# A change to a kernel

A Trainium2 kernel in raw Bass. Each change is traced through the code before it is run; then its result is given, and at the end why.

## The inputs

From the reference program:

~~~python
kernel_name = 'mk_hybrid_d1_jaxref_r8_3efc69'
~~~

The reference program's inputs, by name, type and shape:

~~~text
L0_attn_a_x: float32 [16, 256, 128]
L0_attn_a_Wq: float32 [128, 128]
L0_attn_a_bq: float32 [128]
L0_attn_a_Wk: float32 [128, 128]
L0_attn_a_bk: float32 [128]
L0_attn_a_Wv: float32 [128, 128]
L0_attn_a_bv: float32 [128]
L0_attn_a_Wo: float32 [128, 128]
L0_attn_a_bo: float32 [128]
L0_attn_a_nrope_freq: float32 [1]
L0_attn_b_attn_w: float32 [384, 128]
L0_attn_b_attn_b: float32 [384]
L0_attn_b_out_w: float32 [128, 128]
L0_attn_b_out_b: float32 [128]
L0_ffn_w1_w: float32 [512, 128]
L0_ffn_w1_s: float32 [512]
L0_ffn_w2_w: float32 [512, 128]
L0_ffn_w2_s: float32 [512]
L0_ffn_h1_w: float32 [512, 512]
L0_ffn_h1_s: float32 [512]
L0_ffn_h2_w: float32 [512, 512]
L0_ffn_h2_s: float32 [512]
L0_ffn_w3_w: float32 [128, 512]
L0_ffn_w3_s: float32 [128]
~~~

## The kernel

This version passes the check below. Parts that the changes do not touch are left out, as marked.

~~~python
from contextlib import ExitStack
import concourse.bass as bass
import numpy as np
from concourse import mybir
F32 = mybir.dt.float32
F32R = mybir.dt.float32r
BF16 = mybir.dt.bfloat16
I32 = mybir.dt.int32
ALU = mybir.AluOpType
ACT = mybir.ActivationFunctionType
AX = mybir.AxisListType
P = 128
# ... lines 13 to 15 left out
TILES = TOK // P
# ... lines 17 to 33 left out
COLS = {}
for _name, _n in (("s1", KC), ("s2", KC), ("h1s", KC), ("h2s", KC), ("b_content", 1), ("b_spatial", 1), ("b_swapped", 1),
                  ("bq_b", 1), ("bk_b", 1), ("freq", 1), ("exponent", 1), ("sign", 1), ("factor", 1), ("w3s", 1)):
    COLS[_name] = (sum(n for _, n in COLS.values()), _n)
N_COLS = sum(n for _, n in COLS.values())
# ... lines 39 to 43 left out
    def after(self, n):
        return Block(self.pair + (self.odd + n) // 2, (self.odd + n) % 2)
# ... lines 46 to 50 left out
def is_block(b, t):
    return isinstance(b.t, int) and b.t == t
def build(nc, io):
    ctx = ExitStack()
    with ctx:
# ... lines 56 to 60 left out
        banks5 = ctx.enter_context(nc.psum_tensor("banks5", [P, 5, 512], F32))
        banks = [banks5[:, i, :] for i in range(5)]
        banks3 = ctx.enter_context(nc.psum_tensor("banks3", [P, 3, 512], F32))
        X = sb("X", [P, B * T // P, E])
        ident = sb("ident", [P, P])
# ... lines 66 to 78 left out
        def col(name, i=0):
            at, _ = COLS[name]
# ... lines 81 to 97 left out
        def pool_constants(pool):
# ... lines 99 to 101 left out
            nc.gpsimd.memset(ident[:, :], 0.0).then_inc(s_const, 1)
            pool.wait_ge(s_const, 4)
            nc.gpsimd.affine_select(out=ident[:, :], in_=ident[:, :], compare_op=ALU.not_equal, fill=1.0,
                                    base=0, pattern=[[-1, P]], channel_multiplier=1).then_inc(s_const, 1)
        CONSTANTS = 5
        class Norm:
# ... lines 108 to 115 left out
            def dve(self, dve, b, first):
                self.dve_stats(dve, b)
                self.dve_apply(dve, b, first)
# ... lines 119 to 125 left out
            def dve_apply(self, dve, b, first):
                t = b.t
                dve.wait_ge(self.rstd, t + 1)
                if not first:
# ... lines 130 to 133 left out
            def pool_apply(self, pool, b):
                t = b.t
                pool.wait_ge(self.rstd, t + 1)
                wait(pool, self.read, t)
# ... lines 138 to 159 left out
            def pe(self, pe, b, bank):
                pe.wait_ge(self.xn, TILES * (b.t + 1))
                for s in range(TILES):
                    last = nc.tensor.transpose(bank[:, s * P:(s + 1) * P], xn[:, s, :], ident[:, :])
# ... lines 164 to 166 left out
        def mm(out, lhsT, rhs, start=True, stop=True):
            return nc.tensor.matmul(out, lhsT, rhs, start=start, stop=stop)
        def project(bank, w, xT):
            return mm(bank[:, :], w, xT)
        def token_major(bank, xT, w):
            for s in range(TILES):
                last = mm(bank[:, s * P:(s + 1) * P], xT[:, s * P:(s + 1) * P], w)
# ... lines 174 to 176 left out
        def wait(engine, semaphore, value):
            if not isinstance(value, int) or value > 0:
                engine.wait_ge(semaphore, value)
        LAST = BLOCKS - 1
        FIRST_BLOCK, SECOND_BLOCK = Block(0, 0), Block(0, 1)
# ... lines 182 to 202 left out
        def pool_b_constants(pool):
            nc.gpsimd.memset(constant_rows[:, :, :], 0.0).then_inc(s_cr, 1)
            nc.gpsimd.memset(ident_b[:, :], 0.0).then_inc(s_cp, 1)
            nc.gpsimd.memset(mask[:, :, :], 0.0).then_inc(s_cp, 1)
            pool.wait_ge(s_cr, 1)
            nc.gpsimd.memset(constant_rows[0:1, 1, :], 1.0).then_inc(s_cr, 1)
            pool.wait_ge(s_cp, 2)
            nc.gpsimd.affine_select(out=ident_b[:, :], in_=ident_b[:, :], compare_op=ALU.not_equal, fill=1.0,
                                    base=0, pattern=[[-1, P]], channel_multiplier=1).then_inc(s_cp, 1)
            nc.gpsimd.affine_select(out=mask[:, 0:3:2, :], in_=mask[:, 0:3:2, :], compare_op=ALU.is_ge, fill=MASKED,
                                    base=0, pattern=[[0, 2], [-1, P]], channel_multiplier=1).then_inc(s_cp, 1)
# ... lines 214 to 220 left out
        def attention_a(link):
# ... lines 222 to 245 left out
            o_bank = banks3[:, 2, :]
# ... lines 247 to 256 left out
            s_v = sem("a_v_product")
            s_st = sem("a_rope_straight")
            s_tu = sem("a_rope_turned")
# ... lines 260 to 264 left out
            s_vr = sem("a_v_ready")
# ... lines 266 to 272 left out
            s_oc = sem("a_outputs_copied")
            s_y = sem("a_projected")
            s_bo = sem("a_bias_added_to_x")
            s_half = sem("a_x_updated_by_first_head")
            s_done = sem("a_x_updated")
            def sp_program(sp):
                sp.dma_start(wA[:, :, :], io["wA"].rearrange("p (w e) -> p w e", e=E)).then_inc(s_w, 16)
                sp.dma_start(X[:, TILES:2 * TILES, :], x_dram[:, TILES:2 * TILES, :]).then_inc(s_x1, 16)
                sp.dma_start(rows[:, :, :], io["rows"].rearrange("p (r e) -> p r e", e=E)).then_inc(s_in, 16)
                for n in (FIRST_BLOCK, SECOND_BLOCK):
                    ffn["sp_piece"](sp, n, True)
                sp.dma_start(X[:, 2 * TILES:, :], x_dram[:, 2 * TILES:, :]).then_inc(s_x2, 16)
                blocks = [Block(i // 2, i % 2) for i in range(BLOCKS)]
                for n in blocks:
                    sp_moves(sp, n)
                    if n.t >= 1:
                        for piece in blocks[2:4] if n.t == 1 else blocks[n.t + 2:n.t + 3]:
                            ffn["sp_piece"](sp, piece, False)
# ... lines 291 to 296 stand in the diff
                sp.wait_ge(s_co, t + 1)
                for i, to in enumerate((qT, kT)):
                    sp.dma_start(to[n.odd][0:P:2, :], content[HALF_P * i:HALF_P * (i + 1), :]).then_inc(s_mc, 16)
                sp.wait_ge(s_ro, t + 1)
                for i, to in enumerate((qT, kT)):
                    sp.dma_start(to[n.odd][1:P:2, :], spatial[HALF_P * i:HALF_P * (i + 1), :]).then_inc(s_ms, 16)
            def pool_tables(pool):
                nc.gpsimd.iota(posi[:, :], pattern=[[1, T]], base=0, channel_multiplier=0).then_inc(s_tab, 1)
                pool.wait_ge(s_cols, 16)
                pool.wait_ge(s_tabd, 3)
                nc.gpsimd.tensor_tensor(tcol[:, 3:4], tcol[:, 2:3], col("exponent"), ALU.pow).then_inc(s_tab, 1)
            def act_tables(act):
                act.wait_ge(s_cols, 16)
                nc.scalar.activation(tcol[:, 0:1], col("freq"), ACT.Exp, scale=-1.0).then_inc(s_taba, 1)
                act.wait_ge(s_tabd, 6)
                nc.scalar.activation(tab[1][:, :], tab[0][:, :], ACT.Sin).then_inc(s_taba, 1)
                nc.scalar.activation(tab[2][:, :], tab[3][:, :], ACT.Sin).then_inc(s_taba, 1)
            def dve_tables(dve):
# ... lines 315 to 323 left out
            def dve_angles(dve):
                dve.wait_ge(s_tab, 2)
                nc.vector.tensor_copy(tab[1][:, :], posi[:, :]).then_inc(s_tabd, 1)
                dve.wait_ge(s_tabd, 4)
                nc.vector.tensor_scalar(tab[2][:, :], tab[1][:, :], tcol[:, 3:4], float(ANGLE_STEP / 2),
                                        ALU.mult, ALU.mult).then_inc(s_tabd, 1)
                dve.wait_ge(s_tabd, 5)
                nc.vector.tensor_scalar_min(tab[0][:, :], tab[2][:, :], BELOW_PI)
                nc.vector.tensor_scalar(tab[3][:, :], tab[2][:, :], -1.0, float(np.pi / 2),
                                        ALU.mult, ALU.add).then_inc(s_tabd, 1)
            def dve_products(dve):
                dve.wait_ge(s_taba, 3)
                dve.wait_ge(s_cols, 16)
                nc.vector.tensor_tensor(tab[0][:, :], tab[1][:, :], tab[2][:, :], ALU.mult).then_inc(s_tabd, 1)
                nc.vector.tensor_tensor(tab[3][:, :], tab[1][:, :], tab[1][:, :], ALU.mult).then_inc(s_tabd, 1)
                dve.wait_ge(s_tabd, 8)
                nc.vector.tensor_scalar(S[:, :], tab[0][:, :], col("sign"), 2.0, ALU.mult, ALU.mult).then_inc(s_tr, 1)
                nc.vector.tensor_scalar(tab[1][:, :], tab[3][:, :], col("factor"), -2.0,
# ... lines 342 to 349 stand in the diff
                project(misc, wA[:, W_SWAPPED, :], xnT[n.odd][:, :]).then_inc(s_wr, 1)
            def pe_content(pe, n):
                wait(pe, s_co, n.t)
                project(content_bank, wA[:, W_CONTENT, :], xnT[n.odd][:, :]).then_inc(s_wc, 1)
# ... lines 354 to 361 stand in the diff
                    pe.wait_ge(s_mc, 16 * MOVES * (b.t + 1))
                    pe.wait_ge(s_ms, 16 * MOVES * (b.t + 1))
                wait(pe, s_ex, UNITS * b.t + HA * s)
                for qt in range(2):
                    for h in range(HA):
                        at = slice(DA * h, DA * (h + 1))
                        last = mm(score[:, h, qt * T:(qt + 1) * T],
                                  qT[b.odd][at, s * T + qt * P:s * T + (qt + 1) * P],
                                  kT[b.odd][at, s * T:(s + 1) * T])
                last.then_inc(s_sc, 1)
            def pe_probT(pe, b, s, h):
                pe.wait_ge(s_ex, UNITS * b.t + HA * s + h + 1)
                wait(pe, s_pc[h], SEQS * b.t + s)
                for kc in range(2):
                    for qt in range(2):
                        last = nc.tensor.transpose(pT_bank[h][:, kc * T + qt * P:kc * T + (qt + 1) * P],
                                                   prob[s][:, h, qt, kc * P:(kc + 1) * P], ident[:, :])
                last.then_inc(s_pt[h], 1)
            def pe_pv(pe, b, s):
                for h in range(HA):
                    pe.wait_ge(s_pc[h], SEQS * b.t + s + 1)
                if s == 0:
                    wait(pe, s_oc, b.t)
                    pe.wait_ge(s_vr, b.t + 1)
                for kc in range(2):
                    for h in range(HA):
                        at = slice(DA * h, DA * (h + 1))
                        last = mm(o_bank[at, s * T:(s + 1) * T], v[b.odd][:, 2 * s + kc, at], probT[h][:, kc, :],
                                  start=kc == 0, stop=kc == 1)
                last.then_inc(s_pv, 1)
            def pe_out(pe, b, bank0=content_bank, bank1=spatial_bank):
                pe.wait_ge(s_oc, b.t + 1)
                for s in range(TILES):
                    for h, bank in enumerate((bank0, bank1)):
                        at = slice(DA * h, DA * (h + 1))
                        last = mm(bank[:, s * P:(s + 1) * P], oT[at, s * P:(s + 1) * P], wA[at, WO, :])
                last.then_inc(s_y, 1)
            def pe_body(pe, b, before, one, two):
                n1, n2 = b.after(1), b.after(2)
                nxt = link["next"]
                pe_scores(pe, b, 1)
                for h in range(HA):
                    pe_probT(pe, b, 0, h)
                if one:
                    pe_v(pe, n1)
                pe_pv(pe, b, 0)
                if not two:
                    pe.wait_ge(s_vr, BLOCKS)
                    ffn["pe_total"](pe)
                if before:
                    pe.wait_ge(s_co, b.t + 2)
                    pe.wait_ge(s_st, b.t + 2)
                    pe_out(pe, b.after(-1))
                if not two:
                    pe.wait_ge(ffn["s_flag"], 1)
                    nxt["pe_T"](pe, FIRST_BLOCK, misc)
                if one:
                    pe_scores(pe, n1, 0)
                if two:
                    pe_T(pe, n2)
                for h in range(HA):
                    pe_probT(pe, b, 1, h)
                if two:
                    pe_swapped(pe, n2)
                    if before:
                        pe.wait_ge(s_half, b.t)
                    pe_content(pe, n2)
                    if before:
                        pe.wait_ge(s_done, b.t)
                    pe_spatial(pe, n2)
# ... lines 432 to 449 stand in the diff
            def pe_last(pe, parts):
                nxt = link["next"]
                before_last = LAST_BLOCK.after(-1)
                pe_pv(pe, before_last, 1)
                pe.wait_ge(s_half, BLOCKS - 2)
                nxt["pe_gate"](pe, FIRST_BLOCK, 0, parts)
                pe_scores(pe, LAST_BLOCK, 1)
                pe.wait_ge(s_done, BLOCKS - 2)
                nxt["pe_T"](pe, SECOND_BLOCK)
                for h in range(HA):
                    pe_probT(pe, LAST_BLOCK, 0, h)
                pe_pv(pe, LAST_BLOCK, 0)
                pe_out(pe, before_last, pT_bank[0], pT_bank[1])
                pe.wait_ge(s_ex, UNITS * BLOCKS)
                nxt["pe_gate"](pe, FIRST_BLOCK, 1, parts)
                nxt["pe_gate"](pe, FIRST_BLOCK, 2, parts)
                pe.wait_ge(s_done, BLOCKS - 1)
                for h in range(HA):
# ... lines 468 to 471 left out
                pe_out(pe, LAST_BLOCK, o_bank, spatial_bank)
# ... lines 473 to 477 left out
            def act_content(act, n):
                act.wait_ge(s_wc, n.t + 1)
                wait(act, s_mc, 16 * MOVES * n.t)
                nc.scalar.activation(content[:, :], content_bank[:, :], ACT.Identity, bias=b_content[:, :],
                                     scale=col("factor")).then_inc(s_co, 1)
            def act_exp(act, b, s):
                act.wait_ge(s_nm, SEQS * b.t + s + 1)
                wait(act, s_in_, b.t - 1)
                for h in range(HA):
                    wait(act, s_pt[h], SEQS * (b.t - 1) + s + 1)
# ... lines 488 to 492 left out
            def act_probT(act, b, s, h):
                act.wait_ge(s_pt[h], SEQS * b.t + s + 1)
                wait(act, s_pv, SEQS * b.t + s)
                nc.scalar.activation(probT[h][:, :, :], pT_bank[h][:, :].rearrange("p (k q) -> p k q", k=2),
                                     ACT.Copy).then_inc(s_pc[h], 1)
            def act_out(act, b):
                act.wait_ge(s_pv, SEQS * (b.t + 1))
                wait(act, s_y, b.t)
                nc.scalar.activation(oT[:, :], o_bank[:, :], ACT.Copy).then_inc(s_oc, 1)
            def act_body(act, b, before, one, two):
                n1, n2 = b.after(1), b.after(2)
# ... lines 504 to 506 left out
                if two and not is_block(b, 0):
                    ffn["beside"]["act"](act, n2)
                for h in range(HA):
                    act_probT(act, b, 0, h)
                act_exp(act, b, 1)
                if two:
                    norm.act_apply(act, n2)
                    act_xT(act, n2)
                else:
                    nxt["act_xhi"](act, FIRST_BLOCK, misc)
                for h in range(HA):
                    act_probT(act, b, 1, h)
                if one:
                    act_exp(act, n1, 0)
                if two:
                    act_content(act, n2)
                if is_block(b, 0):
                    ffn["beside"]["act"](act, n2)
            def act_program(act):
                act_xT(act, FIRST_BLOCK)
                nc.scalar.preload_act_table(ACT.Exp)
# ... lines 528 to 537 stand in the diff
                nxt["act_tanh"](act, FIRST_BLOCK, 0)
                act_out(act, LAST_BLOCK.after(-1))
                nxt["act_xhi"](act, SECOND_BLOCK)
                for h in range(HA):
                    act_probT(act, LAST_BLOCK, 0, h)
                act_exp(act, LAST_BLOCK, 1)
                nxt["act_hhi"](act, FIRST_BLOCK, 0)
                nxt["act_tanh"](act, FIRST_BLOCK, 1)
                nxt["act_tanh"](act, FIRST_BLOCK, 2)
                for h in range(HA):
                    act_probT(act, LAST_BLOCK, 1, h)
                nxt["act_hhi"](act, FIRST_BLOCK, 1)
                nxt["act_tanh"](act, FIRST_BLOCK, 3)
                nxt["act_hhi"](act, FIRST_BLOCK, 2)
                act_out(act, LAST_BLOCK)
                nxt["act_hhi"](act, FIRST_BLOCK, 3)
            def as_seqs(ap):
                return ap.rearrange("p (s t) -> p s t", s=SEQS)
            def dve_swapped(dve, n):
                dve.wait_ge(s_wr, n.t + 1)
                wait(dve, s_ro, n.t)
                nc.vector.scalar_tensor_tensor(
                    out=as_seqs(turned[:, :]), in0=as_seqs(misc[:, :]), scalar=col("b_swapped"),
                    in1=S[:, :].unsqueeze(1).to_broadcast([P, SEQS, T]), op0=ALU.add, op1=ALU.mult).then_inc(s_tu, 1)
            def dve_spatial(dve, n):
                dve.wait_ge(s_ws, n.t + 1)
                wait(dve, s_ro, n.t)
                nc.vector.scalar_tensor_tensor(
                    out=as_seqs(straight[:, :]), in0=as_seqs(spatial_bank[:, :]), scalar=col("b_spatial"),
                    in1=C[:, :].unsqueeze(1).to_broadcast([P, SEQS, T]), op0=ALU.add, op1=ALU.mult).then_inc(s_st, 1)
            def dve_v(dve, n):
                dve.wait_ge(s_v, n.t + 1)
                nc.vector.tensor_tensor(v[n.odd][:, :, :], tiles_of(misc), row4("bv"), ALU.add).then_inc(s_vr, 1)
            def dve_max(dve, b, s):
                dve.wait_ge(s_sc, SEQS * b.t + s + 1)
                wait(dve, s_ex, UNITS * (b.t - 1) + HA * (s + 1))
                nc.vector.reduce_max(nm[s][:, :, :], score[:, :, :].rearrange("p h (q k) -> p h q k", q=2),
                                     AX.X, negate=True).then_inc(s_nm, 1)
            def dve_inverse(dve, b):
                dve.wait_ge(s_ex, UNITS * (b.t + 1))
                nc.vector.reciprocal(inv[b.odd][:, :, :, :], total[b.odd][:, :, :, :]).then_inc(s_in_, 1)
            def dve_update(dve, b, h, bank):
                dve.wait_ge(s_y, b.t + 1)
                dve.wait_ge(s_in_, b.t + 1)
                dve.wait_ge(s_half if h else s_bo, b.t + 1)
                for s in range(TILES):
                    x = X[:, bass.ds(TILES * b.t + s, 1), :]
                    last = nc.vector.scalar_tensor_tensor(
                        out=x, in0=tiles_of(bank)[:, s:s + 1, :], scalar=inv[b.odd][:, s // 2, h, s % 2:s % 2 + 1],
                        in1=x, op0=ALU.mult, op1=ALU.add)
                last.then_inc(s_done if h else s_half, 1)
            def dve_body(dve, b, before, one, two):
                n1, n2 = b.after(1), b.after(2)
                nxt = link["next"]
                if not two:
                    return dve_sixth(dve, b)
                norm.dve_stats(dve, n2)
                dve_max(dve, b, 1)
# ... lines 596 to 613 stand in the diff
                nxt = link["next"]
                dve_max(dve, b, 1)
                ffn["beside"]["dve"](dve, LAST_BLOCK)
                ffn["dve_total"](dve)
                dve_v(dve, LAST_BLOCK)
                ffn["dve_flag"](dve)
                dve.wait_ge(nxt["norm"].xn, TILES)
                nxt["norm"].dve_stats(dve, SECOND_BLOCK)
                dve_inverse(dve, b.after(-1))
                dve_update(dve, b.after(-1), 0, content_bank)
                nxt["dve_xlo"](dve, FIRST_BLOCK, misc)
                dve_max(dve, LAST_BLOCK, 0)
                dve_update(dve, b.after(-1), 1, spatial_bank)
            def dve_program(dve):
                b0, b1 = Block(0, 0), Block(0, 1)
                dve.wait_ge(s_x0, 16)
# ... lines 630 to 648 stand in the diff
                nxt = link["next"]
                dve_max(dve, LAST_BLOCK, 1)
                dve_inverse(dve, LAST_BLOCK.after(-1))
                nxt["dve_gate"](dve, b0, 0, hi=False)
                nxt["dve_xlo"](dve, b1)
                for h in range(HA):
                    dve_update(dve, LAST_BLOCK.after(-1), h, pT_bank[h])
                for c in range(1, KC):
                    nxt["dve_gate"](dve, b0, c, hi=False)
                dve_inverse(dve, LAST_BLOCK)
                dve_update(dve, LAST_BLOCK, 0, o_bank)
                dve_update(dve, LAST_BLOCK, 1, spatial_bank)
            def dve_tail(dve, c):
                pass
            def pool_rope(pool, n):
                pool.wait_ge(s_st, n.t + 1)
                pool.wait_ge(s_tu, n.t + 1)
                wait(pool, s_ms, 16 * MOVES * n.t)
                nc.gpsimd.tensor_tensor(spatial[:, :], straight[:, :], turned[:, :], ALU.add).then_inc(s_ro, 1)
            def pool_body(pool, b, before, one, two):
                if two:
                    norm.pool(pool, b.after(2), True)
                    norm.pool_shift(pool, b.after(2))
                else:
                    after = link["next"]["norm"]
                    pool.wait_ge(norm.read, BLOCKS)
                    after.pool_apply(pool, FIRST_BLOCK)
# ... lines 676 to 686 stand in the diff
                    ffn["beside"]["pool"](pool, b.after(2))
                if is_block(b, LAST - 2):
                    link["next"]["norm"].pool(pool, FIRST_BLOCK)
# ... lines 690 to 699 stand in the diff
                nxt = link["next"]
                pool.wait_ge(s_nm, SEQS * BLOCKS)
                nc.gpsimd.tensor_tensor(xblk(LAST), xblk(LAST), row4("bo"), ALU.add).then_inc(s_bo, 1)
                for c in range(KC):
                    nxt["pool_hlo"](pool, b0, c)
            return Stage(done=s_done, sp=sp_program, act_tables=act_tables, act=act_program, dve_tables=dve_tables,
                         dve=dve_program, dve_tail=dve_tail, pool_tables=pool_tables, pool=pool_program, pe=pe_program,
                         pe_last=pe_last, pe_tail=pe_tail, act_tail=lambda act, c: None, pool_tail=lambda pool, c: None)
        ffn = {}
        GENERAL = ((0, 0), (0, 1), (1, 0))
        WHOLE = ((0, 0), (0, 1))
        def ffn_weights():
            whi = sb("whi", [P, WCOLS], F32R)
            wlo = sb("wlo", [P, WCOLS], F32R)
            piece = 704
            stage = sb("w_stage", [P, 2, piece])
            s_w = [sem(f"f_weights_loaded{i}") for i in range(2)]
# ... lines 717 to 741 left out
            def dve_piece(dve, b):
                dve.wait_ge(s_lo, b.t + 1)
                wait(dve, s_sm, b.t)
# ... lines 745 to 747 left out
            def dve_scales(dve):
# ... lines 749 to 760 left out
            def pe_total(pe):
                pe.wait_ge(s_cnt, 1)
                pe.wait_ge(s_sc, 3)
                mm(banks[1][0:1, 0:1], some_row[:, :], ones[:, :]).then_inc(s_all, 1)
            ffn["beside"] = {"act": act_piece, "dve": dve_piece, "pool": pool_piece}
            ffn.update(flag=flag, s_flag=s_flag, whi=whi, wlo=wlo, s_lo=s_lo, n=n, sc=sc, s_sc=s_sc)
            at = 0
            for name, k, m in (("w1", 1, HID), ("w2", 1, HID), ("h1", KC, HID), ("h2", KC, HID), ("w3", KC, E)):
                ffn[name] = [w[:, at:at + k * m].rearrange("p (k m) -> p k m", k=k) for w in (whi, wlo)]
                at += k * m
            ffn.update(dve_total=dve_total, dve_flag=dve_flag, pe_total=pe_total, dve_scales=dve_scales, sp_piece=sp_piece)
        def feed_forward(layer, link):
# ... lines 773 to 778 left out
            th, uu, hf, gf, yT, sc = (ffn[k] for k in ("th", "u", "hf", "gf", "yT", "sc"))
# ... lines 780 to 800 left out
            def product(out, w, x, kcs, sl, parts):
                terms = [(w[i][:, kc, sl], x[j][kc]) for kc in range(kcs) for i, j in parts]
                for n, (l, r) in enumerate(terms):
                    last = mm(out, l, r, start=n == 0, stop=n == len(terms) - 1)
                return last
            def pe_gate(pe, n, c, parts, pair=None):
# ... lines 807 to 814 left out
                elif c >= 2:
                    pe.wait_ge(s_hf[c % 2], 2 * t + c // 2)
                sl = slice(c * P, (c + 1) * P)
                product(a_bank[slot][:, :], ffn["w1"], x, 1, sl, parts)
                product(b_bank[slot][:, :], ffn["w2"], x, 1, sl, parts).then_inc(s_ab, 1)
            def pe_hidden(pe, b, second, parts, beside=None):
                t = b.t
                x = (g1hi, g1lo) if second else (hhi[b.odd], hlo[b.odd])
                w = ffn["h2" if second else "h1"]
                ready = s_glo if second else s_hlo
                for c in range(KC):
                    pe.wait_ge(s_ghi[c % 2], 4 * t + 2 * second + c // 2)
                    for kc in range(KC):
                        if c == 0:
                            pe.wait_ge(ready[kc % 2], (4 * t if second else 2 * t) + kc // 2 + 1)
                        for n, (i, j) in enumerate(parts):
                            last = mm(z_bank[c % 2], w[i][:, kc, c * P:(c + 1) * P], x[j][:, kc, :],
                                      start=kc == 0 and n == 0, stop=kc == KC - 1 and n == len(parts) - 1)
                    last.then_inc(s_z, 1)
                    if beside:
                        beside(c)
            def pe_down(pe, b, parts):
                t = b.t
                for kc in range(KC):
                    pe.wait_ge(s_glo[kc % 2], 4 * t + 2 + kc // 2 + 1)
                    for n, (i, j) in enumerate(parts):
                        last = mm(y_bank, ffn["w3"][i][:, kc, :], (g2hi, g2lo)[j][:, kc, :],
                                  start=kc == 0 and n == 0, stop=kc == KC - 1 and n == len(parts) - 1)
                last.then_inc(s_y, 1)
            def pe_yT(pe, b):
                pe.wait_ge(s_ys, b.t + 1)
                for s in range(TILES):
                    last = nc.tensor.transpose(y_bank[:, s * P:(s + 1) * P], yT[:, s * P:(s + 1) * P], ident[:, :])
                last.then_inc(s_yt, 1)
            def pe_T(pe, n, bank=t_bank):
                norm.pe(pe, n, bank)
            def pe_blocks(pe, parts):
                prev, nxt = link["prev"], link["next"]
                def body(pe, b, before, one, two):
                    n1, n2 = b.after(1), b.after(2)
                    def beside_first(c):
                        if one:
                            pe_gate(pe, n1, c, parts)
                        if is_block(b, 0):
                            prev["pe_tail"](pe, "first", c)
                        if nxt:
                            nxt["pe_front"](pe, b, "first", c)
                    def beside_second(c):
                        if before and c == 0:
                            pe_yT(pe, b.after(-1))
                        if two and c == 2:
                            pe_T(pe, n2)
# ... lines 867 to 904 left out
            def act_body(act, b, before, one, two):
                nxt = link["next"]
                n1, n2 = b.after(1), b.after(2)
                for c in range(KC):
                    act_gelu(act, b, False, c)
                    if one:
                        act_tanh(act, n1, c)
                    if nxt:
                        nxt["act_front"](act, b, "first", c)
# ... lines 914 to 921 left out
            def act_down(act, b):
                act.wait_ge(s_y, b.t + 1)
                wait(act, s_yt, b.t)
# ... lines 925 to 957 left out
            def dve_body(dve, b, before, one, two):
                prev, nxt = link["prev"], link["next"]
                n1, n2 = b.after(1), b.after(2)
                for c in range(KC):
                    if nxt:
                        nxt["dve_front"](dve, b, "first", c)
                    if one:
                        dve_gate(dve, n1, c)
# ... lines 966 to 1004 left out
            def pool_body(pool, b, before, one, two):
                prev, nxt = link["prev"], link["next"]
                for c in range(KC):
                    pool_glo(pool, b, False, c)
                    for gate in GATES_BEHIND[c]:
                        if gate == KC - 1 and is_block(b, 0):
                            prev["pool_tail"](pool, "first")
# ... lines 1012 to 1015 left out
                    if nxt:
                        nxt["pool_front"](pool, b, "first", c)
# ... lines 1018 to 1028 left out
            return Stage(done=s_done, norm=norm, products=s_z, hi_written=s_ghi, gates_read=s_hf, split_written=s_xlo,
                         pe_T=pe_T, pe_gate=pe_gate, pe_blocks=pe_blocks, pe_tail=pe_tail, act_xhi=act_xhi,
                         act_tanh=act_tanh, act=act_program, act_tail=act_tail, act_hhi=act_hhi, dve_xlo=dve_xlo, dve_gate=dve_gate, dve_hlo=dve_hlo,
                         dve=dve_program, dve_tail=dve_tail, dve_down=dve_down, pool_hlo=pool_hlo, pool=pool_program)
        def attention_b(link):
# ... lines 1034 to 1053 left out
            o_bank = banks3[:, 2, :]
# ... lines 1055 to 1058 left out
            s_hi, s_lo, s_vr = sem("b_hi_ready"), sem("b_lo_ready"), sem("b_v_ready")
            s_st = [sem(f"b_rows_stored{i}") for i in range(2)]
            s_ld = [[sem(f"b_rows_loaded{half}_{i}") for i in range(2)] for half in range(HALVES)]
# ... lines 1062 to 1066 left out
            s_ml = [[sem(f"b_max_rows_loaded{half}_{i}") for i in range(2)] for half in range(HALVES)]
# ... lines 1068 to 1096 left out
            def pe_T(pe, n):
                norm.pe(pe, n, misc)
# ... lines 1099 to 1104 left out
            def pe_v(pe, n, tiles=range(TILES)):
                for s in tiles:
                    last = mm(misc[:, s * P:(s + 1) * P], xnT[n.odd][:, s * P:(s + 1) * P], wB[:, WV, :])
                if s == TILES - 1:
                    last.then_inc(s_v, 1)
# ... lines 1110 to 1112 left out
            def pe_first(pe, m, n, pairs):
# ... lines 1114 to 1118 left out
                for p in pairs:
                    wait(pe, s_red, UNITS * m.t + PAIRS * n - p)
                for qt, into in ((1, slice(P, 3 * P)), (0, slice(0, P))):
                    for p in pairs:
                        for j in (2 * p, 2 * p + 1):
                            mm(first_pass[:, j, into], q[rows_of(j), g, at + qt * P:at + (qt + 1) * P],
                               k[rows_of(j), g, at:at + (qt + 1) * P], start=qt == 1, stop=False)
                for p in pairs:
                    for j in (2 * p, 2 * p + 1):
                        out = first_pass[:, j, 0:3 * P].rearrange("p (c k) -> p c k", c=3)
                        last = mm(out[:, 0:3:2, :], ident_b[:, :], mask[:, 0:3:2, :], start=False, stop=True)
                    last.then_inc(s_p1, 1)
            def pe_maxT(pe, m, half):
                pe.wait_ge(s_mx, 2 * (HALVES * m.t + half + 1))
                for s in range(SEQS):
                    for qt in range(2):
                        tile = 2 * s + qt
                        last = nc.tensor.transpose(misc[0:2 * GROUPS, tile * P:(tile + 1) * P],
                                                   mx[half][:, s, qt, :, :], ident[:, :])
# ... lines 1138 to 1140 left out
            def pe_second(pe, b, n, p):
# ... lines 1142 to 1146 left out
                else:
                    wait(pe, s_ex, UNITS * b.t + PAIRS * n + p)
# ... lines 1149 to 1151 left out
                for i, j in heads:
                    out = banks2[:, i, 0:3 * P].rearrange("p (c q) -> p c q", c=3)
                    mm(out[:, 0:3:2, :], ks[b.odd][rows_of(j), g, at:at + P], qs[b.odd][rows_of(j), g, at:at + T])
                for i, j in heads:
                    last = mm(banks2[:, i, P:2 * P], ks[b.odd][rows_of(j), g, at + P:at + T],
                              qs[b.odd][rows_of(j), g, at + P:at + T])
                last.then_inc(s_p2, 1)
            def pe_values(pe, b, n):
# ... lines 1160 to 1163 left out
                if s == 0:
                    wait(pe, s_oc, GROUPS * b.t + g)
                if n == 0:
                    pe.wait_ge(s_vr, b.t + 1)
                for kc in range(2):
                    for j in range(GROUPS):
                        pr = prob[n % 2][:, j // 2, :, j % 2, :]
                        last = mm(o_bank[QUART * j:QUART * j + REP, s * T + kc * P:(s + 1) * T],
# ... lines 1172 to 1174 left out
            def pe_values_in_parts(pe, b, n):
# ... lines 1176 to 1178 left out
                for p, done in ((0, s_pv0), (1, s_pv)):
                    pe.wait_ge(s_ms, UNITS * b.t + PAIRS * n + p + 1)
                    for kc in range(2):
                        for j in (2 * p, 2 * p + 1):
                            pr = prob[n % 2][:, p, :, j % 2, :]
                            last = mm(o_bank[QUART * j:QUART * j + REP, s * T + kc * P:(s + 1) * T],
# ... lines 1185 to 1187 left out
            def pe_step(pe, b, n, before, one, two, parts=None):
                prev, nxt = link["prev"], link["next"]
                n1, n2 = b.after(1), b.after(2)
# ... lines 1191 to 1196 left out
                if one:
                    pe_first(pe, n1, n, (1,))
# ... lines 1199 to 1203 left out
                if one:
                    pe_first(pe, n1, n, (0,))
                if is_block(b, 0) and n == 1:
                    pe.wait_ge(prev["done"], BLOCKS)
                if not one and n > 2:
                    if n == 3:
                        pe.wait_ge(nxt["split_written"], 1)
                    for _ in range(2):
                        mm(misc[:, :], ident_b[:, :], mask[:, :, :].rearrange("p g k -> p (g k)"))
                if n:
                    pe_values(pe, b, n - 1)
                elif before:
# ... lines 1216 to 1221 left out
                if not one and n == T_AT:
                    pe.wait_ge(s_nm, HALVES * BLOCKS)
                    nxt["pe_T"](pe, FIRST_BLOCK)
                if not one and n in GATE_AT:
                    nxt["pe_gate"](pe, FIRST_BLOCK, GATE_AT[n], parts, HEAD_PAIR)
            def pe_between(pe, b, n, before, two):
                n1, n2 = b.after(1), b.after(2)
# ... lines 1229 to 1231 left out
                if two and n == T_AT:
                    pe.wait_ge(s_nm, HALVES * (b.t + 1))
                    pe_T(pe, n2)
# ... lines 1235 to 1238 left out
                if n == V_AT:
# ... lines 1240 to 1243 left out
                    pe_v(pe, n1, range(TILES // 2))
                if n == V_AT + 1:
                    pe_v(pe, n1, range(TILES // 2, TILES))
                if n == MAX0_AT:
                    pe.wait_ge(s_vr, b.t + 2)
                    pe_maxT(pe, n1, 0)
# ... lines 1250 to 1257 left out
            def pe_front(pe, b, at, c):
                if is_block(b, LAST - 1):
                    if at == "first" and c == 1:
                        pe.wait_ge(s_wB, 16)
                        pe.wait_ge(link["prev"]["split_written"], BLOCKS)
                        pe_T(pe, FIRST_BLOCK)
                    if at == "first" and c == 2:
                        pe_q(pe, FIRST_BLOCK)
                    if at == "first" and c == 3:
                        pe_k(pe, FIRST_BLOCK)
                    if at == "second" and c == 0:
                        pe.wait_ge(s_lo, 2)
                        pe_v(pe, FIRST_BLOCK)
                    if at == "second" and c == 2:
                        pe.wait_ge(s_vr, 1)
                        pe_T(pe, SECOND_BLOCK)
                    if at == "second" and c == 3:
                        pe_q(pe, SECOND_BLOCK)
                if is_block(b, LAST) and (at, c) == ("first", 0):
                    pe_k(pe, SECOND_BLOCK)
                if is_block(b, LAST):
                    if at == "first" and c == 0:
# ... lines 1280 to 1282 left out
                    pe_first(pe, FIRST_BLOCK, c if at == "first" else HALF + c, (1, 0))
# ... lines 1284 to 1291 left out
            def pe_last(pe, parts):
# ... lines 1293 to 1298 left out
                nxt["pe_T"](pe, SECOND_BLOCK)
            def pe_tail(pe, at, c):
                if (at, c) == ("second", KC - 1):
                    pe.wait_ge(s_oc, GROUPS * BLOCKS)
                    pe_out(pe, LAST_BLOCK, o_bank)
# ... lines 1304 to 1306 left out
            def act_hi(act, n, k):
                act.wait_ge(s_k if k else s_q, n.t + 1)
                wait(act, s_st[1 - n.odd], STORES * (n.pair + n.odd))
                nc.scalar.activation(split["k_hi" if k else "q_hi"][:, :], misc[:, :], ACT.Identity,
                                     bias=col("bk_b" if k else "bq_b")).then_inc(s_hi, 1)
            def act_exp(act, b, n, p):
# ... lines 1313 to 1315 left out
                elif p == 0:
                    wait(act, s_pv, STEPS * b.t + n - 1)
# ... lines 1318 to 1320 left out
            def act_out(act, b, g):
                act.wait_ge(s_pv, STEPS * b.t + SEQS * (g + 1))
                if g == 0:
                    wait(act, s_os, 16 * b.t)
                nc.scalar.activation(o_sb[:, g, :], o_bank[:, :], ACT.Copy).then_inc(s_oc, 1)
            def act_max(act, m, half):
                act.wait_ge(s_mt, HALVES * m.t + half + 1)
                wait(act, s_ml[half][1 - m.odd], 16 * (m.pair + m.odd))
# ... lines 1329 to 1334 left out
            def act_body(act, b, before, one, two):
                prev, nxt = link["prev"], link["next"]
                n1, n2 = b.after(1), b.after(2)
                for n in range(STEPS):
# ... lines 1339 to 1349 left out
                    if one and n == MAX0_AT:
                        act_max(act, n1, 0)
# ... lines 1352 to 1354 left out
                    if one and n == MAX0_AT:
                        act_max_rows(act, n1, 0)
# ... lines 1357 to 1369 left out
                if not one:
                    act_out(act, b, GROUPS - 1)
                    nxt["act_tanh"](act, FIRST_BLOCK, KC - 1, HEAD_PAIR)
                    nxt["act_xhi"](act, SECOND_BLOCK)
            def act_front(act, b, at, c):
                if is_block(b, LAST - 1):
                    n, c0 = (FIRST_BLOCK, 1) if at == "first" else (SECOND_BLOCK, 2)
# ... lines 1377 to 1380 left out
                if is_block(b, LAST) and (at, c) == ("first", 0):
                    act_hi(act, SECOND_BLOCK, 1)
# ... lines 1383 to 1396 left out
            def dve_v(dve, n):
                dve.wait_ge(s_v, n.t + 1)
                nc.vector.tensor_tensor(
                    va[n.odd][:, :, :, 0:DB], misc[:, :].rearrange("p (s h d) -> p s h d", s=TILES, h=HB),
                    row4("bv_b").rearrange("p s (h d) -> p s h d", h=HB), ALU.add).then_inc(s_vr, 1)
# ... lines 1402 to 1408 left out
            def dve_max(dve, m, half):
                dve.wait_ge(s_red, UNITS * m.t + UNITS // HALVES * (half + 1))
                wait(dve, s_mt, HALVES * (m.t - 1) + half + 1)
                part = seg[:, 2 * half:2 * half + 2, :, :, :]
                nc.vector.tensor_copy(mx[half][:, :, 0, :, :].rearrange("p s j g -> p g s j"),
                                      part[:, :, :, :, 0]).then_inc(s_mx, 1)
                nc.vector.tensor_tensor(mx[half][:, :, 1, :, :].rearrange("p s j g -> p g s j"),
                                        part[:, :, :, :, 1], part[:, :, :, :, 2], ALU.max).then_inc(s_mx, 1)
# ... lines 1417 to 1423 left out
            def dve_body(dve, b, before, one, two):
                prev, nxt = link["prev"], link["next"]
                n1, n2 = b.after(1), b.after(2)
                three = two and not is_block(b, LAST - 2)
                dve_max(dve, b, 1)
                for n in range(STEPS):
                    if is_block(b, 0) and n == 0:
                        norm.dve_stats(dve, n2)
                    elif two and n == 0:
# ... lines 1433 to 1435 left out
                    if one:
                        dve_first(dve, n1, n, (1,))
# ... lines 1438 to 1441 left out
                    if one and n == V_AT + 1:
                        dve_v(dve, n1)
                    if one and before and n == OUT_AT:
                        dve_down(dve, b.after(-1))
                    if one:
                        dve_first(dve, n1, n, (0,))
# ... lines 1448 to 1451 left out
                    if one and n == MAX0_AT - 2:
                        dve_max(dve, n1, 0)
# ... lines 1454 to 1458 left out
                    if not one and n == T_AT:
                        nxt["dve_xlo"](dve, FIRST_BLOCK)
                        nxt["norm"].dve_stats(dve, SECOND_BLOCK)
# ... lines 1462 to 1466 left out
                if not one:
                    nxt["norm"].dve_apply(dve, SECOND_BLOCK, False)
# ... lines 1469 to 1471 left out
                    nxt["dve_xlo"](dve, SECOND_BLOCK)
            def dve_front(dve, b, at, c):
# ... lines 1474 to 1479 left out
                if is_block(b, LAST - 1) and at == "first" and c == 3:
                    dve_lo(dve, FIRST_BLOCK, 0)
                    norm.dve_stats(dve, SECOND_BLOCK)
                if is_block(b, LAST - 1) and at == "between":
                    dve_lo(dve, FIRST_BLOCK, 1)
                if is_block(b, LAST - 1) and at == "second":
                    norm.dve_apply(dve, SECOND_BLOCK, False)
                    dve_v(dve, FIRST_BLOCK)
                    nc.vector.memset(va[1][:, :, :, DB:], 1.0).then_inc(s_c, 1)
                    dve_lo(dve, SECOND_BLOCK, 0)
                if is_block(b, LAST) and (at, c) == ("first", 0):
                    dve_lo(dve, SECOND_BLOCK, 1)
                if is_block(b, LAST) and at == "first":
                    dve_first(dve, FIRST_BLOCK, c, (1, 0))
                    if c == KC - 1:
                        dve_max(dve, FIRST_BLOCK, 0)
# ... lines 1496 to 1502 left out
            def dve_tail(dve, c):
                if c == 0:
                    dve_inverse(dve, LAST_BLOCK)
                if c == KC:
                    dve_down(dve, LAST_BLOCK, o_bank)
# ... lines 1508 to 1521 left out
            def pool_body(pool, b, before, one, two):
                nxt = link["next"]
                for n in range(STEPS):
# ... lines 1525 to 1534 left out
                    if not one and n == 3:
                        nxt["norm"].pool(pool, SECOND_BLOCK)
# ... lines 1537 to 1541 left out
            def pool_front(pool, b, at, c):
                if is_block(b, LAST - 2) and (at, c) == ("second", 1):
                    norm.pool(pool, FIRST_BLOCK)
                if is_block(b, LAST - 1) and (at, c) == ("first", KC - 1):
                    norm.pool(pool, SECOND_BLOCK)
# ... lines 1547 to 1551 left out
            def pool_tail(pool, c):
                if c == "first":
# ... lines 1554 to 1562 left out
            def sp_store_rows(sp, n, v, name):
                dram, parts = (q_dram, ("hi", "lo", "hi")) if name == "q" else (k_dram, ("hi", "hi", "lo"))
                sp.wait_ge(s_lo, v[f"{name}_lo"])
                for c, part in enumerate(parts):
                    sp.dma_start(dram[n.odd].ap()[:, c, :, :], split[f"{name}_{part}"][:, :].bitcast(F32))\
# ... lines 1568 to 1600 left out
            def sp_body(sp, b, before, one, two):
                n1, n2 = b.after(-1), b.after(2)
                out_at = out_values(sp, n1) if before else None
                rows_at = rows_values(sp, n2) if two else None
                if before:
                    sp_out_store(sp, n1, out_at)
# ... lines 1607 to 1610 left out
                if before:
                    sp_inverse_store(sp, n1, out_at)
                if two:
                    sp_store_rows(sp, n2, rows_at, "k")
                if before:
                    sp_inverse_load(sp, n1, out_at)
                if two:
                    sp_load_rows(sp, n2, rows_at, False)
            def sp_program(sp):
                sp.wait_ge(s_i, 16 * 4)
                for n in (FIRST_BLOCK, SECOND_BLOCK):
# ... lines 1622 to 1637 left out
        for name, made in (("th", "tanh"), ("u", "gate"), ("hf", "hidden"), ("gf", "gelu")):
            ffn[name] = [sb(f"f_{made}{i}", [P, TOK]) for i in range(2)]
# ... lines 1640 to 1651 left out
        links = [{"prev": None, "next": None} for _ in range(4)]
# ... lines 1653 to 1656 left out
        ffn["yT"] = sb("f_yT", [P, TOK])
# ... lines 1658 to 1671 left out
        def pe_load_flag(pe):
            pe.wait_ge(ffn["s_lo"], ffn["n"])
            pe.wait_ge(ffn["s_flag"], 1)
            ffn["flag_value"] = pe.value_load(ffn["flag"][0:1, 0:1], min_val=0, max_val=P * WCOLS)
        ffn["pe_load_flag"] = pe_load_flag
        def pe_either(pe, program):
            with pe.If(ffn["flag_value"] == 0):
# ... lines 1679 to 1683 left out
        def _(sp):
# ... lines 1685 to 1690 left out
        def _(act):
# ... lines 1692 to 1696 left out
        def _(dve):
# ... lines 1698 to 1702 left out
        def _(pool):
# ... lines 1704 to 1708 left out
        def _(pe):
# ... lines 1710 to 1762 left out
~~~

## The check

Each version is built for the chip and then run in the instruction-level simulator with its race detector on. The run must end, and the outputs must be finite and agree with the reference within bounds. A version can fail by a data race, a semaphore race, a deadlock, NaN or inf, wrong values, a read of memory that it has not written, or a refusal by the build. The simulator fills memory that was never written with NaN and refuses most reads of bytes that still belong to an earlier tile.

## Change 1, to the kernel above

~~~diff
--- before.py
+++ after.py
@@ -291,6 +291,7 @@
             UNITS = SEQS * HA
             MOVES = 2
             HALF_P = P // 2
+            WARM = 12
             def sp_moves(sp, n):
                 t = n.t
                 wait(sp, s_sc, SEQS * (t - 1))
@@ -342,8 +343,11 @@
                                         ALU.mult, ALU.mult).then_inc(s_tabd, 1)
                 dve.wait_ge(s_tabd, 9)
                 nc.vector.tensor_scalar_add(C[:, :], tab[1][:, :], col("factor")).then_inc(s_tr, 1)
-            def pe_T(pe, n):
-                wait(pe, s_vr, n.t)
+            def pe_T(pe, n, first=False):
+                if first:
+                    wait(pe, s_tu, n.t)
+                else:
+                    wait(pe, s_vr, n.t)
                 norm.pe(pe, n, misc)
             def pe_swapped(pe, n):
                 pe.wait_ge(s_xT, n.t + 1)
@@ -354,8 +358,8 @@
             def pe_spatial(pe, n):
                 wait(pe, s_st, n.t)
                 project(spatial_bank, wA[:, W_SPATIAL, :], xnT[n.odd][:, :]).then_inc(s_ws, 1)
-            def pe_v(pe, n):
-                pe.wait_ge(s_tu, n.t + 1)
+            def pe_v(pe, n, behind=1):
+                pe.wait_ge(s_tu, n.t + behind)
                 token_major(misc, xnT[n.odd][:, :], wA[:, WV, :]).then_inc(s_v, 1)
             def pe_scores(pe, b, s):
                 if s == 0:
@@ -432,18 +436,20 @@
                     pe_pv(pe, b, 1)
             def pe_program(pe):
                 pe.wait_ge(s_const, CONSTANTS)
+                b0, b1 = FIRST_BLOCK, SECOND_BLOCK
+                for _ in range(WARM):
+                    mm(o_bank[:, 0:P], ident[:, :], ident[:, :])
+                pe_T(pe, b0)
                 pe.wait_ge(s_w, 16)
-                b0, b1 = FIRST_BLOCK, SECOND_BLOCK
-                pe_T(pe, b0)
                 pe_swapped(pe, b0)
                 pe_spatial(pe, b0)
                 pe_content(pe, b0)
-                pe_v(pe, b0)
-                pe_T(pe, b1)
-                pe_scores(pe, b0, 0)
+                pe_T(pe, b1, True)
                 pe_swapped(pe, b1)
                 pe_spatial(pe, b1)
+                pe_scores(pe, b0, 0)
                 pe_content(pe, b1)
+                pe_v(pe, b0, 2)
                 pe_body(pe, b0, False, True, True)
                 run_inner(pe, pe_body)
                 ffn["pe_load_flag"](pe)
@@ -528,10 +534,10 @@
                 act.wait_ge(s_bc, 1)
                 act_content(act, FIRST_BLOCK)
                 act_xT(act, SECOND_BLOCK)
-                ffn["beside"]["act"](act, FIRST_BLOCK)
+                for n in (FIRST_BLOCK, SECOND_BLOCK):
+                    ffn["beside"]["act"](act, n)
+                act_content(act, SECOND_BLOCK)
                 act_exp(act, FIRST_BLOCK, 0)
-                act_content(act, SECOND_BLOCK)
-                ffn["beside"]["act"](act, SECOND_BLOCK)
                 act_body(act, FIRST_BLOCK, False, True, True)
                 run_inner(act, act_body)
                 nxt = link["next"]
@@ -596,18 +602,16 @@
                 dve_v(dve, n1)
                 if before:
                     dve_inverse(dve, b.after(-1))
-                if not is_block(b, 0):
-                    ffn["beside"]["dve"](dve, n1)
+                ffn["beside"]["dve"](dve, b if is_block(b, 0) else n1)
                 if before:
                     dve_update(dve, b.after(-1), 0, content_bank)
                 dve_max(dve, n1, 0)
                 if before:
                     dve_update(dve, b.after(-1), 1, spatial_bank)
+                else:
+                    ffn["beside"]["dve"](dve, n1)
                 dve_swapped(dve, n2)
                 dve_spatial(dve, n2)
-                if is_block(b, 0):
-                    ffn["beside"]["dve"](dve, b)
-                    ffn["beside"]["dve"](dve, n1)
                 if is_block(b, LAST - 2):
                     nxt["norm"].dve_stats(dve, FIRST_BLOCK)
             def dve_sixth(dve, b):
@@ -630,19 +634,19 @@
                 norm.dve_stats(dve, b0)
                 dve_angles(dve)
                 norm.dve_apply(dve, b0, True)
-                dve_products(dve)
                 dve.wait_ge(s_x1, 16)
                 norm.dve_stats(dve, b1)
+                dve_products(dve)
                 dve.wait_ge(s_tr, 2)
                 dve_swapped(dve, b0)
                 dve_spatial(dve, b0)
                 norm.dve_apply(dve, b1, False)
+                ffn["dve_scales"](dve)
+                dve_swapped(dve, b1)
+                dve_spatial(dve, b1)
+                dve_max(dve, b0, 0)
                 dve.wait_ge(s_in, 16)
                 dve_v(dve, b0)
-                ffn["dve_scales"](dve)
-                dve_max(dve, b0, 0)
-                dve_swapped(dve, b1)
-                dve_spatial(dve, b1)
                 dve.wait_ge(s_x2, 16)
                 dve_body(dve, b0, False, True, True)
                 run_inner(dve, dve_body)
@@ -676,11 +680,10 @@
                     after.pool(pool, SECOND_BLOCK)
                     after.pool_apply(pool, SECOND_BLOCK)
                 nc.gpsimd.tensor_tensor(xblk(b.t), xblk(b.t), row4("bo"), ALU.add).then_inc(s_bo, 1)
+                if two and not is_block(b, 0):
+                    ffn["beside"]["pool"](pool, b.after(2))
                 if is_block(b, 0):
-                    ffn["beside"]["pool"](pool, b)
-                    ffn["beside"]["pool"](pool, b.after(1))
-                elif two:
-                    ffn["beside"]["pool"](pool, b.after(2))
+                    pool_b_constants(pool)
                 if two:
                     pool_rope(pool, b.after(2))
                 if is_block(b, 0):
@@ -690,10 +693,11 @@
             def pool_program(pool):
                 b0, b1 = Block(0, 0), Block(0, 1)
                 norm.pool(pool, b0)
-                pool_b_constants(pool)
                 norm.pool(pool, b1)
                 pool_rope(pool, b0)
                 pool_rope(pool, b1)
+                for n in (b0, b1):
+                    ffn["beside"]["pool"](pool, n)
                 pool.wait_ge(s_in, 16)
                 pool_body(pool, b0, False, True, True)
                 run_inner(pool, pool_body)
~~~

### Trace

**Step 1. The diff, hunk by hunk.**
- `WARM = 12`: a constant.
- `pe_T` gains `first`: the gate on writing `misc` becomes `s_tu >= n.t` in place of `s_vr >= n.t`.
- `pe_v` gains `behind=1`: its gate is `s_tu >= n.t + behind`.
- `pe_program`: twelve matmuls on `o_bank[:, 0:P]` from `ident`; `pe_T(b0)` moves ahead of `s_w`; `pe_v(b0)` moves from before `pe_T(b1)` to the end of the prologue as `pe_v(pe, b0, 2)`; `pe_scores(b0, 0)` moves behind `pe_spatial(b1)`.
- `act_program`: both weight pieces, then `act_content(b1)`, then `act_exp(b0, 0)`.
- `dve_body`: the places of the weight pieces for block 0 change.
- `dve_program`: `dve_products` goes behind the statistics of b1; `dve_scales`, `dve_swapped(b1)`, `dve_spatial(b1)` and `dve_max(b0, 0)` now precede `dve_v(b0)`.
- `pool_body` and `pool_program`: `pool_b_constants` moves into block 0's body, and the pieces of b0 and b1 move into the prologue.

**Step 2. The warm matmuls.** `ident` is F32 in SBUF and complete once `pe.wait_ge(s_const, CONSTANTS)` passes, with `CONSTANTS = 5`. The output is 128 fp32 columns of one bank, `banks3[:, 2, :]`. Each uses start=True, so nothing is accumulated. Does the leftover matter? `pe_pv` writes the bank later on the same engine with `start=kc == 0`, and the Trainium skill's TensorE page says that matmuls start and complete in program order. `act_out` reads only after `s_pv >= 2`. All columns it reads have been rewritten by `pe_pv`. Closed.

**Step 3. `pe_T(b0)` before `s_w`.** It reads `xn` and `ident`, gated by `pe.wait_ge(self.xn, TILES * (b.t + 1))`, and no weights. `pe_swapped(b0)`, the first reader of `wA`, still follows `pe.wait_ge(s_w, 16)`. Closed.

**Step 4. Users of `misc` on PE, in the new order.** They are T(b0), swapped(b0), T(b1), swapped(b1), v(b0), then v(b1) in `pe_body(b0)`, then T(b2). Each writer must follow the previous reader.
- swapped(b0): `s_xT >= 1`, so the copy of T(b0) is done.
- T(b1): `wait(pe, s_tu, n.t)` is `s_tu >= 1`, so `dve_swapped(b0)` has read `misc`.
- swapped(b1): `s_xT >= 2`.
- v(b0): `s_tu >= 0 + 2`, so `dve_swapped(b1)` has read.
- v(b1): the call is `pe_v(pe, n1)` with the default, so `s_tu >= 1 + 1 = 2`. That value was already needed for v(b0).

The last gate says nothing about `dve_v(b0)`, which reads `tiles_of(misc)` and increments `s_vr`. In the old order T(b1) stood between the two, with `s_vr >= 1`. That wait is gone. Does another path order the read?

**Step 5. Paths from `dve_v(b0)` to `pe_v(b1)`.** Between v(b0) and v(b1) PE issues these waits:
- `pe_scores(b0, 1)`: the block under `if s == 0` is skipped; `wait(pe, s_ex, UNITS * b.t + HA * s)` is `s_ex >= HA`, the first sequence's exponentials.
- `pe_probT(b0, 0, h)`: `s_ex >= h + 1`; the `s_pc` wait is for 0 and is dropped.
- `pe_v(b1)`: `s_tu >= 2`.

`s_ex >= HA` comes from `act_exp(b0, 0)`, which waits for `s_nm >= 1`, the increment of `dve_max(b0, 0)`. The waits on `s_in_` and `s_pt` are for values that are not positive. In the new `dve_program`, `dve_max(dve, b0, 0)` is followed by `dve.wait_ge(s_in, 16)` and only then by `dve_v(dve, b0)`. The signal that releases PE is therefore raised before the read of `misc`, and the read may also be held by the load of `rows`. `s_tu = 2` was raised still earlier. Lines 488 to 492 of `act_exp` are left out, but nothing printed there or around it names `s_vr`.

The first wait on `s_vr` after this on PE is in `pe_pv(b0, 0)`, `pe.wait_ge(s_vr, b.t + 1)`, and it follows `pe_v(n1)` in `pe_body`. So the matmuls of v(b1) may write all 512 columns of `misc` while `dve_v(b0)` reads the same bank. In a typical run the exponentials may take longer than the read, but that is time and not order. The PSUM page says that a TensorE write against a VectorE read on one bank and quadrant is a collision that the hardware does not arbitrate.

**Step 6. Middle and last blocks.** For block b, `pe_T(n2)` still waits with `first=False` on `s_vr >= n2.t`, thus v(n1) has been read; swapped(n2) follows; the next `pe_v` waits for `s_tu`, raised after that. The hole is confined to block 0.

**Step 7. Cycles in the prologue.** `dve_swapped(b1)` needs `s_wr >= 2` and `s_ro >= 1`; `pool_rope(b0)` needs only `s_st`, `s_tu >= 1`. `pe_scores(b0, 0)` needs the moves of b0, which need `s_co >= 1` and `s_ro >= 1`, both available. `pe_content(b1)` needs `s_co >= 1`. `dve_v(b0)` needs `s_v >= 1`, and v(b0) needs only `s_tu >= 2`, which is earlier on DVE. No cycle shows here.

**Step 8. `xnT[0]` kept longer.** v(b0) now reads `xnT[0]` late. Its next writer, `act_xT(b2)`, needs T(b2), which PE issues after v(b0) and v(b1) and behind `s_vr >= 2`. Closed.

**Step 9. Weight pieces and constants.** ACT does pieces 0 and 1 before `act_exp(b0, 0)`; Pool does them after `pool_rope(b1)`; DVE does them in `dve_body(b0)`. Both loads are issued early by `ffn["sp_piece"](sp, n, True)`. The bodies of the ACT and Pool pieces are left out. The consumers of `ident_b` and `mask` sit in the second attention, and their waits on `s_cp` are left out too. No fault is claimed for either.

**Step 10. `dve_products` later.** It still waits for `s_taba >= 3`, so both Sin activations have read `tab[0]` and `tab[3]`; `dve.wait_ge(s_tr, 2)` still precedes `dve_swapped(b0)`. Closed.

**Step 11. Weighing.** One fault stands: `dve_v(b0)` reading `misc` and `pe_v(b1)` writing it have no ordering between them, since the removed `s_vr` wait of T(b1) was the only one and `s_tu >= 2` is already spent. Values might survive a favourable schedule, yet the detector should see the unordered pair in block 0. The forecast is a data race on the `misc` PSUM bank.

Verdict before the run: it fails with a data race (chance of passing: 8 in 100).

### Result

The version failed with a data race.

~~~text
PsumBankConflict: PSUM bank conflict (core 0): PE WRITE(banks5) and the earlier DVE READ(banks5) both use PSUM bank 1, partitions 0-31, and nothing orders them: the earlier instruction is DVE instruction #46 and engine PE is only synchronized with DVE instructions through #45.
Prior Instruction I-2215 : DVE TensorTensor wait:S[a_v_product]>=1 out=[dt.float32@a_v0_set:[[512, 128], [1, 512]]] in=[dt.float32@banks5_set+512:[[2560, 128], [1, 512]], dt.float32@rows_set:[[512, 128], [0, 4], [1, 128]]] op=AluOpType.add  update:S[a_v_ready]++1
Current Instruction I-5475 :  PE Matmult wait:S[a_rope_turned]>=2 out=[dt.float32@banks5_set+512:[[2560, 128], [1, 128]]] in=[dt.float32@wA_set+384:[[640, 128], [1, 128]], dt.float32@xnT1_set:[[512, 128], [1, 128]]] start_tensor_calc=True stop_tensor_calc=True tile_size=(128, 128) tile_position=(0, 0) 
~~~

## Trying a fix

Step 5 found it: the DVE read of PSUM bank 1 (instruction #46, raising `a_v_ready`) is `dve_v(b0)`; the PE Matmult with `a_rope_turned` >= 2 is `pe_v(b1)`. Each `pe_v` must follow the preceding value read; gating `pe_v` itself covers every call.

~~~diff
--- before.py
+++ after.py
@@ -360,4 +360,5 @@
                 project(spatial_bank, wA[:, W_SPATIAL, :], xnT[n.odd][:, :]).then_inc(s_ws, 1)
             def pe_v(pe, n, behind=1):
+                wait(pe, s_vr, n.t)
                 pe.wait_ge(s_tu, n.t + behind)
                 token_major(misc, xnT[n.odd][:, :], wA[:, WV, :]).then_inc(s_v, 1)
~~~

For b1 the new wait is `s_vr >= 1`, raised by `dve_v(b0)`, which needs only earlier PE work and the rows load, so no cycle appears. For b0 it vanishes; later blocks already passed the same count in `pe_T`. The moved prologue and its scores keep their counts. The remaining risk is a hidden second fault in the left-out weight pieces, `dve_scales` or second attention constants. Chance of passing: 85 in 100.

The patched version passed the check.

The run confirms that the wait for `dve_v(b0)` removes the reported conflict and deadlocks nothing in the check; the patched version was not run on a chip. The patch cures the fault and gives up only the unsafe overlap. Later blocks gain no order, as `pe_T` already waits for that count. The forecast's "needs only earlier PE work and the rows load" is false: `dve_swapped(b1)`, ahead on DVE, waits for Pool's `s_ro` >= 1.

## Why change 1 failed

The deciding rule is the PSUM page's: a TensorE write and a VectorE read of one bank and quadrant must be ordered. Before the change, T(b1) stood between the two products and waited for `s_vr` >= 1. On DVE, `dve_v(b0)` also came before `dve_swapped(b1)` and `dve_max(b0, 0)`, so the `s_tu` >= 2 of `pe_v(b1)` and the `s_ex` wait before it covered the read as well. The change removed the wait and put both of those signals ahead of the read. A chip does not arbitrate: an overlap raises an error and spoils the read, and an earlier write would replace the values of v(b0). How often that happens was not measured.

The trace in hindsight. The forecast of the trace was right, by the real cause, and Step 5 decided it. Steps 4 and 6 hold as well: `s_tu` asks 2 for both products, and `pe_T(n2)` asks `s_vr` >= 2 in block 0. Step 11 is false where it calls the removed `s_vr` wait of T(b1) the only order: in the old DVE order `s_tu` >= 2 was raised after `dve_v(b0)` and gave the same order, which moving `dve_v(b0)` took away.

Step 5 leaned on left-out lines of `act_exp`; the message, with PE known only through #45, settles that doubt. Step 9 left the bodies of the weight pieces and the `s_cp` waits open. The patched version keeps that order, so the check met no fault there. No second fault showed.

To carry over. When a prologue is reordered so that two writes of one PSUM bank become neighbours on PE, check that the second is ordered after the bank's last reader, by that reader's semaphore or by a signal raised behind it, since a gate on an earlier reader may already be met. Check again when the reader's own engine is reordered, since a signal that used to follow the read may now precede it.
